# A change to a kernel

A Trainium2 kernel in raw Bass. Each change is traced through the code before it is run; then its result is given, and at the end why.

## The inputs

From the reference program:

~~~python
kernel_name = 'mk_adaln_d1_jaxref_r4_e0b12a'
_drawn_inputs = setup_inputs
def setup_inputs(seed: int=0):
    np.random.seed(seed)
    _w = jnp.asarray
    def _L0_attn_setup():
        import jax, jax.numpy as jnp
        import numpy as np
        key = jax.random.key(seed)
        k1, k2, k3 = jax.random.split(key, 3)
        N, S, D = (8, 512, 256)
        x = jax.random.normal(k1, (N, S, D), dtype=jnp.float32)
        std = np.sqrt(2.0 / D).astype(np.float32)
        w_lhs = jax.random.normal(k2, (1, 1, D), dtype=jnp.float32) * std
        w_rhs = jax.random.normal(k3, (1, 1, D), dtype=jnp.float32) * std
        return {'x': x, 'w_lhs': w_lhs, 'w_rhs': w_rhs}
    _L0_attn_in = _L0_attn_setup()
    def _L0_ffn_setup():
        import jax, jax.numpy as jnp
        import numpy as np
        HIDDEN = 256
        INTER = 1024
        key = jax.random.key(seed)
        k1, k2, k3, k4, k5 = jax.random.split(key, 5)
        hidden_states = jax.random.normal(k1, (4, 512, HIDDEN), dtype=jnp.float32)
        W1 = jax.random.normal(k2, (HIDDEN, INTER), dtype=jnp.float32) * (1.0 / np.sqrt(HIDDEN))
        b1 = jax.random.normal(k3, (INTER,), dtype=jnp.float32) * 0.02
        W2 = jax.random.normal(k4, (INTER, HIDDEN), dtype=jnp.float32) * (1.0 / np.sqrt(INTER))
        b2 = jax.random.normal(k5, (HIDDEN,), dtype=jnp.float32) * 0.02
        return {'hidden_states': hidden_states, 'W1': W1, 'b1': b1, 'W2': W2, 'b2': b2}
    _L0_ffn_in = _L0_ffn_setup()
    _L0_c = _w((lambda *s: np.random.randn(*s).astype(np.float32) * 0.05)(8, 256))
    _L0_wmod = _w((lambda *s: np.random.randn(*s).astype(np.float32) * 0.05)(256, 6 * 256) * 256 ** (-0.5))
    _d = {'L0_attn_x': _L0_attn_in['x'], 'L0_attn_w_lhs': _L0_attn_in['w_lhs'], 'L0_attn_w_rhs': _L0_attn_in['w_rhs'], 'L0_ffn_W1': _L0_ffn_in['W1'], 'L0_ffn_b1': _L0_ffn_in['b1'], 'L0_ffn_W2': _L0_ffn_in['W2'], 'L0_ffn_b2': _L0_ffn_in['b2'], 'L0_c': _L0_c, 'L0_wmod': _L0_wmod}
    _x0 = _d['L0_attn_x']
    _d['L0_attn_x'] = jax.random.normal(jax.random.fold_in(jax.random.key(seed), 1), (8, 1024, 256), dtype=_x0.dtype)
    del _x0
    return _d
def setup_inputs(seed=0):
    import zlib
    import numpy as np
    out = dict(_drawn_inputs(seed))
    spreads = {}
    factors = {'L0_attn_w_lhs': 8.0, 'L0_attn_w_rhs': 8.0, 'L0_ffn_b1': 8.0, 'L0_ffn_b2': 8.0}
    for name, (base, spread) in spreads.items():
        noise = np.random.default_rng([zlib.crc32(name.encode()), seed]).standard_normal(out[name].shape)
        drawn = base * np.exp(spread * noise) if base else spread * noise
        out[name] = jnp.asarray(drawn.astype(out[name].dtype))
    for name, factor in factors.items():
        out[name] = (out[name] * factor).astype(out[name].dtype)
    return out
~~~

## The kernel

This version passes the check below. Parts that the changes do not touch are left out, as marked.

~~~python
from contextlib import ExitStack
import concourse.bass as bass
from concourse import mybir
F32 = mybir.dt.float32
F32R = mybir.dt.float32r
ALU = mybir.AluOpType
ACT = mybir.ActivationFunctionType
P = 128
EPS = 1e-5
STEPS = {
    "pe": """
        F.0- F.1- SC.0 SC.1 SC.2 T2.1- SC.3 SC.4 F.2- SC.5 F.3- F.4- G.0- G.1- SC.6 SC.7 G.2- F.5- G.3- MB.0
# ... lines 13 to 24 left out
    """,
    "pool": """
        N2.1- F.0- F.1- F.2- F.3- XC.0 XC.1 XC.2 F.4- XC.3 F.5- F.6- L1.0+ F.7- F.8- N1.0+ F.9- F.10- F.11-
        F.12- L1.1+ N1.1+ L2.0 F.13- N2.0 F.14- F.15- L2.1
    """,
# ... lines 30 to 63 stand in the diff
    def __init__(self, orders, which, col_base, feature_base):
        suffixes = {"-": "prev", "+": "next"}
        self.steps = {}
        for engine, order in orders.items():
            self.steps[engine] = []
# ... lines 69 to 72 left out
        self.has = which
# ... lines 74 to 86 left out
    def add(name, which, col_base, feature_base, steps=STEPS):
# ... lines 88 to 96 left out
def block_kernel(nc, x, w_lhs, w_rhs, W1, b1, W2, b2, cT, wmod, out):
    NB, ROWS, D = x.shape
    FF = W1.shape[1]
    T = ROWS // P
    DK = D // P
    FT = FF // P
    HR = ROWS // 2
    HT = T // 2
    RING = 3
    VW = D + 2
# ... lines 107 to 110 left out
    PH = phases(NB)
    x_rows = x.rearrange("b (h t p) d -> b h p t d", p=P, h=2)
    out_rows = out.rearrange("b (h t p) d -> b h p t d", p=P, h=2)
    mod_rows = nc.dram_tensor("mod_rows", [NB, 4, D], F32, kind="Internal").ap()
    with ExitStack() as ctx:
        sb = lambda name, shape, dt=F32: ctx.enter_context(nc.sbuf_tensor(name, shape, dt))
        psum = lambda name, shape: ctx.enter_context(nc.psum_tensor(name, shape, F32))
        sem = lambda name: ctx.enter_context(nc.semaphore(name))
        ident = sb("ident", [P, P])
        W1hi, W1lo = sb("W1hi", [P, DK, FF], F32R), sb("W1lo", [P, DK, FF], F32R)
        W2hi, W2lo = sb("W2hi", [P, FT, D], F32R), sb("W2lo", [P, FT, D], F32R)
        b1T, b2T = sb("b1T", [P, FT]), sb("b2T", [P, DK])
# ... lines 123 to 133 stand in the diff
        ln1, ln2 = sb("ln1", [P, HT, D]), sb("ln2", [P, HT, D])
        featT = sb("featT", [P, DK, HR])
        hid = sb("hid", [P, 2, HR])
        hid_hi, hid_lo = sb("hid_hi", [P, RING, HR], F32R), sb("hid_lo", [P, RING, HR], F32R)
        h2hi, h2lo = sb("h2hi", [P, DK, ROWS], F32R), sb("h2lo", [P, DK, ROWS], F32R)
        stats, stats1 = sb("stats", [P, HT, 6]), sb("stats1", [P, HT, 6])
        mv1, nm1, rs1 = sb("mv1", [P, T, 2]), sb("nm1", [P, T]), sb("rs1", [P, T])
        mv2, nm2, rs2 = sb("mv2", [P, T, 2]), sb("nm2", [P, T]), sb("rs2", [P, T])
        var_eps, half_power = sb("var_eps", [P, HT]), sb("half_power", [P, HT])
        row_max = sb("row_max", [P, T])
# ... lines 144 to 151 stand in the diff
        sig1 = hid[:, 1, 64:64 + DK * NB].rearrange("p (k b) -> p k b", b=NB)
        sig2 = hid[:, 1, 128:128 + DK * NB].rearrange("p (k b) -> p k b", b=NB)
        signs = hid[:, 1, 256:256 + 2 * DK * NB].rearrange("p (m k b) -> p m k b", m=2, k=DK)
        mags = hid[:, 1, 320:320 + 2 * DK * NB].rearrange("p (m k b) -> p m k b", m=2, k=DK)
        row_cols = hid[:, 0, 256:256 + NB * 4 * DK]
        by_batch = hid[0:NB * 4 * DK, 0, 384:384 + P]
        score = [psum("score0", [P, ROWS]), psum("score1", [P, ROWS])]
        col = [psum("col0", [P, HR]), psum("col1", [P, HR])]
        acc = psum("acc", [P, 2, 2, D])
        mod_a_ps = score[1][:, 0:2 * DK * NB]
# ... lines 162 to 167 stand in the diff
        mods_stored = sem("mods_stored")
        ln1_in = sem("ln1_in")
        x_in = [sem("x_in0"), sem("x_in1")]
        attn_mod_in, gb_b2_in, gb_in = sem("attn_mod_in"), sem("gb_b2_in"), sem("gb_in")
        stored = [sem("stored0"), sem("stored1")]
        passed = sem("passed")
        const_ready, pool_const = sem("const_ready"), sem("pool_const")
        silu_step, sig_step = sem("silu_step"), sem("sig_step")
        modT_mm, mod_mm, mod_step = sem("modT_mm"), sem("mod_mm"), sem("mod_step")
        row_cols_ready = sem("row_cols_ready")
        modT_ready, mods_ready = sem("modT_ready"), sem("mods_ready")
        w_hi_ready, w_ready = sem("w_hi_ready"), sem("w_ready")
# ... lines 180 to 186 stand in the diff
        ln1_stats, ln1_mv, ln1_eps, ln1_rstd, ln1_done = sem("ln1_stats"), sem("ln1_mv"), sem("ln1_eps"), sem("ln1_rstd"), sem("ln1_done")
        ln2_eps, ln2_rstd, ln2_done = sem("ln2_eps"), sem("ln2_rstd"), sem("ln2_done")
        v_ln, v_hi, v_done = sem("v_ln"), sem("v_hi"), sem("v_done")
        col_done, col_read = sem("col_done"), sem("col_read")
        mod_a_ready, mod_b_ready = sem("mod_a_ready"), sem("mod_b_ready")
        feat_hi, feat_done = sem("feat_hi"), sem("feat_done")
        hid_hi_done, hid_lo_done = sem("hid_hi_done"), sem("hid_lo_done")
        acc_first_done, acc_done, acc_mul, out_done = sem("acc_first_done"), sem("acc_done"), sem("acc_mul"), sem("out_done")
        def wait(eng, semaphore, value):
            if not (isinstance(value, int) and value <= 0):
                eng.wait_ge(semaphore, value)
        def wait_apart(eng, semaphore, value):
            eng.wait_ge(semaphore, value)
            eng.sem_inc(passed, 1)
# ... lines 201 to 207 left out
        block = ctx.enter_context(nc.Block())
        @block.sync
        def _(sp):
            sp.sem_inc(stored[1], 16)
            wmod_rows = wmod.rearrange("(k p) n -> p k n", p=P)
# ... lines 213 to 226 stand in the diff
            def part(b, ph):
                f = b - 1
                if "this" in ph.has:
                    wait(sp, av_read, T * b)
                    sp.dma_start(attn_mod[:].rearrange("p a d -> p (a d)"),
                                 mod_rows[b, 0:2, :].rearrange("a d -> (a d)").partition_broadcast(P)).then_inc(attn_mod_in, 16)
                if "prev" in ph.has:
                    sp.dma_start(gb_all[:], mod_rows[f, 2, :].partition_broadcast(P)).then_inc(gb_in, 16)
                if "this" in ph.has:
                    if ph is not PH["first"]:
# ... lines 237 to 244 stand in the diff
                    sp.dma_start(out_rows[f, 0], x_mlp[:, 0:HT, :]).then_inc(stored[0], 16)
                if "next" in ph.has:
                    sp.wait_ge(col_done, ph.col_base(b) + ph.jobs(COL_JOBS, ("TH", 0)) + DK)
                    sp.dma_start(ln1[:], x_rows[b + 1, 1]).then_inc(ln1_in, 16)
                    sp.wait_ge(xg_done, T // 2 * b + 2)
                    sp.dma_start(x_cur[:, 0:HT, :], x_rows[b + 1, 0]).then_inc(x_in[0], 16)
# ... lines 251 to 263 left out
        def _(pe):
# ... lines 265 to 267 left out
            def modulation_by_feature(parts, modT):
                for n, m in enumerate(parts):
                    for k in range(DK):
                        for kk in range(DK):
                            last = nc.tensor.matmul(modT[:, (n * DK + k) * NB:(n * DK + k + 1) * NB],
# ... lines 273 to 290 stand in the diff
                def second_layer(i):
                    slot, it = i % RING, i % FT
                    pe.wait_ge(hid_hi_done, NF * f + i + 1)
                    if i == 0:
# ... lines 295 to 297 left out
                    for tiles in [range(HT)] if it < FT - 1 else [range(0, 2), range(2, HT)]:
# ... lines 299 to 304 left out
                        for t in tiles:
                            o, lo = acc[:, t // 2, t % 2, :], hid_lo[:, slot, t * P:(t + 1) * P]
                            last = nc.tensor.matmul(o, lo, W2hi[:, it, :], start=False, stop=(it == FT - 1), skip_group_check=True)
                        if tiles[-1] == 1:
                            last.then_inc(acc_first_done, 1)
                    last.then_inc(acc_done, 1)
                for kind, n in ph.steps["pe"]:
# ... lines 312 to 320 stand in the diff
                            pe.wait_ge(sub_done, T * b)
                        else:
                            pe.wait_ge(scores_read, T * b + n - 1)
                        at = first_col[n]
                        for lo_col in range(0, ROWS, HR):
                            start_col = max(at, lo_col)
# ... lines 327 to 337 stand in the diff
                        for i in range(at // P):
                            if i == at // P - 1:
                                pe.wait_ge(scores_read, T * b + i + 1)
                            last = nc.tensor.transpose(score[n % 2][:, i * P:(i + 1) * P], S[:, i, n * P:(n + 1) * P], ident[:])
                        last.then_inc(scores_done, 1)
                    elif kind == "F":
                        half, it = n // FT, n % FT
                        if it == 0:
                            pe.wait_ge(feat_done, features + DK * half)
                        pe.wait_ge(col_read, c - 1)
                        tile, cols = slice(it * P, (it + 1) * P), slice(half * HR, (half + 1) * HR)
                        for kk in range(DK):
                            nc.tensor.matmul(col[cb][:], W1hi[:, kk, tile], h2hi[:, kk, cols], start=(kk == 0), stop=False)
                            nc.tensor.matmul(col[cb][:], W1hi[:, kk, tile], h2lo[:, kk, cols], start=False, stop=False)
                            last = nc.tensor.matmul(col[cb][:], W1lo[:, kk, tile], h2hi[:, kk, cols], start=False, stop=(kk == DK - 1))
# ... lines 353 to 358 stand in the diff
                    elif kind == "MD":
                        pe.wait_ge(row_cols_ready, 1)
# ... lines 361 to 370 stand in the diff
                        for kk in range(DK):
                            wait(pe, col_read, c + kk - 1)
                            for t in range(HT):
                                last = nc.tensor.transpose(col[(cb + kk) % 2][:, t * P:(t + 1) * P], ln[:, t, kk * P:(kk + 1) * P], ident[:])
                            last.then_inc(col_done, 1)
                    elif kind == "MB":
                        if ph is PH["first"]:
                            pe.wait_ge(w_ready, 2)
                        pe.wait_ge(scores_read, T * b + T)
                        for j in range(T):
                            last = nc.tensor.transpose(max_ps[:, j * P:(j + 1) * P], row_max[:, j:j + 1].broadcast_to([P, P]), ident[:])
# ... lines 382 to 397 stand in the diff
            over_batches(pe, part)
        @block.scalar
        def _(act):
            act.wait_ge(c_in, 16)
            nc.scalar.activation(sig, cT_sb, ACT.Exp, scale=-1.0).then_inc(sig_step, 1)
            def part(b, ph):
                f = b - 1
                column, features = ph.col_base(b), ph.feature_base(b)
                for kind, n in ph.steps["act"]:
# ... lines 407 to 409 left out
                    if kind == "F":
# ... lines 411 to 413 left out
                        nc.scalar.activation(hid[:, n % 2, :], col[cb][:], ACT.Relu, bias=b1T[:, n % FT:n % FT + 1]).then_inc(col_read, 1)
                        act.wait_ge(col_read, c + 1)
                        if n >= RING:
                            act.wait_ge(acc_done, NF * f + n - RING + 1)
                        nc.scalar.activation(hid_hi[:, n % RING, :], hid[:, n % 2, :], ACT.Copy).then_inc(hid_hi_done, 1)
                    elif kind in ("TH", "T2"):
# ... lines 420 to 426 stand in the diff
                        for kk in range(DK):
                            act.wait_ge(col_done, c + kk + 1)
                            wait(act, feat_done, q + kk - 1)
                            nc.scalar.activation(featT[:, kk, :], col[(cb + kk) % 2][:], ACT.Identity,
# ... lines 431 to 458 stand in the diff
                        act.wait_ge(sub_done, T * b + n + 1)
# ... lines 460 to 476 stand in the diff
                dve.wait_ge(sig_step, 2)
                V_.reciprocal(sig2, sig1).then_inc(sig_step, 1)
                dve.wait_ge(sig_step, 3)
                V_.tensor_tensor(siluT, cT_sb, sig2, ALU.mult).then_inc(silu_step, 1)
            def modulation_by_feature(first, modT):
                modT = modT.rearrange("p (n b) -> p b n", b=NB)
                for n in range(2):
                    V_.tensor_scalar(mod_cols[:, :, (first + n) * DK:(first + n + 1) * DK], modT[:, :, n * DK:(n + 1) * DK],
                                     1.0 - n, None, ALU.add).then_inc(modT_ready, 1)
# ... lines 486 to 503 left out
            def normalise(out_tiles, in_tiles, nm, rs, h, rstd_done, count, done):
                wait_apart(dve, rstd_done, count)
                for t in range(HT):
                    i = h * HT + t
                    last = V_.tensor_scalar(out_tiles[:, t, :], in_tiles[:, t, :], nm[:, i:i + 1], rs[:, i:i + 1], ALU.add, ALU.mult)
                last.then_inc(done, 1)
            def part(b, ph):
                f = b - 1
                features = ph.feature_base(b)
                for kind, n in ph.steps["dve"]:
                    q = features + ph.jobs(FEATURE_JOBS, (kind, n))
# ... lines 515 to 522 stand in the diff
                    elif kind == "SB":
                        tile = S[:, :, n * P:(n + 1) * P]
                        if n % HT == 0:
                            dve.wait_ge(max_done, 2 * b + n // HT + 1)
# ... lines 527 to 533 stand in the diff
                        e, product = T * b + n + 1, av_ps[n % 2][:, 0:D]
                        dve.wait_ge(av_done, e)
                        V_.reciprocal(inv_sum[:], av_ps[n % 2][:, D:D + 1]).then_inc(inv_ready, 1)
                        dve.wait_ge(inv_ready, e)
                        if n == 0:
                            dve.wait_ge(attn_mod_in, 16 * (b + 1))
                        V_.scalar_tensor_tensor(product, product, inv_sum[:], attn_mod[:, 0, :], ALU.mult, ALU.mult).then_inc(av_scaled, 1)
# ... lines 541 to 554 left out
                    elif kind == "L1":
# ... lines 556 to 559 left out
                        else:
                            dve.wait_ge(ln1_in, 16 * (2 * b + n + 1))
                        for t in range(HT):
                            source = x_cur[:, n * HT + t, :] if ph is PH["before"] else ln1[:, t, :]
                            V_.bn_stats(stats1[:, t, :], source).then_inc(ln1_stats, 1)
                        for t in range(HT):
                            wait_apart(dve, ln1_stats, e + t + 1)
# ... lines 567 to 578 stand in the diff
                        for kk in range(DK):
                            dve.wait_ge(feat_hi, q + kk + 1)
# ... lines 581 to 588 stand in the diff
                                V_.tensor_tensor(h2lo[:, kk, cols], featT[:, kk, :], h2hi[:, kk, cols].bitcast(F32),
                                                 ALU.subtract).then_inc(feat_done, 1)
                    elif kind == "OUT":
                        if n == 0:
                            dve.wait_ge(gb_in, 16 * b)
                            dve.wait_ge(xg_done, T // 2 * b)
                        for a in range(2):
                            if a == 0:
                                dve.wait_ge(acc_first_done, 2 * f + n + 1)
                            else:
                                dve.wait_ge(acc_done, NF * f + FT * (n + 1))
                            V_.tensor_tensor(acc[:, a, :, :], acc[:, a, :, :], gb_all[:].unsqueeze(1).broadcast_to([P, 2, D]),
                                             ALU.mult).then_inc(acc_mul, 1)
                            tiles = slice(n * HT + 2 * a, n * HT + 2 * a + 2)
# ... lines 603 to 624 stand in the diff
                            wait(dve, stored[n // 2], 16 * batch if n == 0 else 32 * batch + 16)
                            dve.wait_ge(gb_b2_in, 16 * (batch + 1))
                        V_.tensor_tensor(x_mlp[:, 2 * n:2 * n + 2, :], x_cur[:, 2 * n:2 * n + 2, :],
                                        gb_b2[:].unsqueeze(1).broadcast_to([P, 2, D]), ALU.add).then_inc(xg_done, 1)
            over_batches(dve, part)
        @block.gpsimd
        def _(pool):
# ... lines 632 to 643 left out
            def normalise(out_tiles, in_tiles, nm, rs, h, rstd_done, count, done):
                wait_apart(pool, rstd_done, count)
                for t in range(HT):
                    i = h * HT + t
                    last = G.tensor_scalar(out_tiles[:, t, :], in_tiles[:, t, :], nm[:, i:i + 1], rs[:, i:i + 1], ALU.add, ALU.mult)
                last.then_inc(done, 1)
            def part(b, ph):
                f = b - 1
                for kind, n in ph.steps["pool"]:
                    if kind == "F":
                        pool.wait_ge(hid_hi_done, NF * f + n + 1)
                        G.tensor_tensor(hid_lo[:, n % RING, :], hid[:, n % 2, :], hid_hi[:, n % RING, :].bitcast(F32),
                                        ALU.subtract).then_inc(hid_lo_done, 1)
                    elif kind == "L1":
                        wait_apart(pool, ln1_mv, HT * (2 * b + 3 + n))
                        statistics(mv1, nm1, rs1, n, ln1_eps, ln1_rstd, 2 * b + 3 + n)
# ... lines 660 to 682 stand in the diff
                    elif kind == "VL":
                        pool.wait_ge(x_in[n], 16 * (b + 1))
# ... lines 685 to 691 stand in the diff
                    elif kind == "XC":
# ... lines 693 to 704 stand in the diff
    import concourse.bacc as bacc
    from concourse.bass_utils import run_bass_kernel_spmd
    def by_feature(v):
        return np.ascontiguousarray(np.asarray(v).reshape(-1, P).T)
# ... lines 709 to 725 left out
~~~

## The check

Each version is built for the chip and then run in the instruction-level simulator with its race detector on. The run must end, and the outputs must be finite and agree with the reference within bounds. A version can fail by a data race, a semaphore race, a deadlock, NaN or inf, wrong values, a read of memory that it has not written, or a refusal by the build. The simulator fills memory that was never written with NaN and refuses most reads of bytes that still belong to an earlier tile.

## Change 1, to the kernel above

~~~diff
--- before.py
+++ after.py
@@ -30,34 +30,32 @@
 }
 BEFORE_STEPS = {
     "pe": """
-        TH.0+ TH.1+
+        MA.0+ T0.0+ SA.0+ T0.1+
     """,
     "act": """
-        L1.0+ TH.0+ TH.1+
+        MA.0+ T0.0+ T0.1+
     """,
     "dve": """
-        L1.0+ SI.0+ L1.1+ MA.0+ N1.1+ TH.0+ TH.1+
+        SI.0+ L1.0+ L1.1+ T0.0+ N0.1+ T0.1+
     """,
     "pool": """
-        L1.0+ N1.0+ L1.1+ TH.0+ TH.1+
+        L1.0+ N0.0+ L1.1+
     """,
 }
 FIRST_STEPS = {
     "pe": """
-        SC.0 SC.1 SC.2 MF.0 SC.3 MD.0 SC.4 SC.5 SC.6 SC.7 MB.0 AV.0 AV.1 TH.0+ AV.2 AV.3 AV.4 TH.1+
+        MF.0 SC.0 SC.1 SC.2 MD.0 SC.3 SC.4 SC.5 SC.6 SC.7 MB.0 TH.0+ AV.0 AV.1 AV.2 AV.3 TH.1+ AV.4
         AV.5 T2.0 AV.6 AV.7
     """,
     "act": """
-        WS.0 V.0 V.1 EX.0 SM.0 EX.1 SM.1 EX.2 EX.3 EX.4 SM.2 SM.3 L1.0+ SM.4 EX.5 EX.6 MC.0 SM.5 EX.7 TH.0+
-        SM.6 TH.1+ SM.7 T2.0
+        WS.0 L1.0+ EX.0 EX.1 EX.2 TH.0+ EX.3 MC.0 EX.4 EX.5 TH.1+ EX.6 EX.7 T2.0
     """,
     "dve": """
-        SC.0 SC.1 SC.2 V.0 MF.0 SC.3 GA.0 SC.4 SC.5 SC.6 SC.7 V.1 SB.0 SB.1 SB.2 SB.3 SB.4 L1.0+ SB.5
-        AV.0 SB.6 SB.7 AV.1 AV.2 L1.1+ AV.3 TH.0+ SM.5 AV.4 TH.1+ AV.5 T2.0 AV.6 AV.7 XG.0 XG.1
+        MF.0 SC.0 SC.1 SC.2 GA.0 SC.3 SC.4 L1.0+ SC.5 SC.6 SC.7 SB.0 SB.1 SB.2 TH.0+ SB.3 AV.0 L1.1+ SB.4
+        AV.1 SB.5 AV.2 SB.6 AV.3 SB.7 TH.1+ AV.4 AV.5 T2.0 AV.6 AV.7 VO.0 XG.0 XG.1
     """,
     "pool": """
-        VL.0 WS.0 VL.1 XC.0 XC.1 XC.2 XC.3 SM.0 SM.1 L1.0+ N1.0+ SM.2 SM.3 SM.4 L1.1+ N1.1+ L2.0 N2.0 SM.6
-        SM.7 L2.1
+        WS.0 L1.0+ N1.0+ XC.0 XC.1 XC.2 XC.3 L1.1+ N1.1+ L2.0 N2.0 L2.1
     """,
 }
 class Phase:
@@ -123,11 +121,18 @@
         wl, wr = sb("wl", [P, DK]), sb("wr", [P, DK])
         mod_cols = sb("mod_cols", [P, NB, 4 * DK])
         mod_a, mod_b = sb("mod_a", [P, 2 * DK]), sb("mod_b", [P, 2 * DK])
+        mod_l, mod_r = sb("mod_l", [P, 2 * DK]), sb("mod_r", [P, 2 * DK])
         attn_mod, gb_b2, gb_all = sb("attn_mod", [P, 2, D]), sb("gb_b2", [P, D]), sb("gb_all", [P, D])
         S = sb("S", [P, T, ROWS])
+        with nc.sbuf_tensor("W1_sb", [P, DK, FF], F32) as W1_sb, nc.sbuf_tensor("W2_sb", [P, FT, D], F32) as W2_sb:
+            pass
         Phi, Plo = sb("Phi", [P, RING, T, P], F32R), sb("Plo", [P, RING, T, P], F32R)
+        with nc.sbuf_tensor("L_first", [P, DK, ROWS], F32) as L_first, nc.sbuf_tensor("R_first", [P, DK, ROWS], F32) as R_first:
+            pass
         Lhi, Llo = sb("Lhi", [P, DK, ROWS], F32R), sb("Llo", [P, DK, ROWS], F32R)
         Rhi, Rlo = sb("Rhi", [P, DK, ROWS], F32R), sb("Rlo", [P, DK, ROWS], F32R)
+        with nc.sbuf_tensor("V_unsplit", [P, T, 2 * VW], F32) as V_unsplit:
+            V_first = V_unsplit[:, :, VW:2 * VW]
         V = sb("V", [P, T, 2 * VW], F32R)
         x_cur = sb("x_cur", [P, T, D])
         x_mlp = sb("x_mlp", [P, T, D])
@@ -144,8 +149,6 @@
         inv_sum = sb("inv_sum", [P, 1])
         wmod_a = S[:, 7, :].rearrange("p (k n) -> p k n", k=DK)
         wmod_b = x_mlp[:].rearrange("p (k m) d -> p k (m d)", k=DK)
-        W1_sb = S[:, 3:5, :]
-        W2_sb = S[:, 5:7, :].rearrange("p a (i d) -> p (a i) d", d=D)
         cT_sb = hid[:, 0, 0:DK * NB].rearrange("p (k b) -> p k b", b=NB)
         siluT = hid[:, 0, 64:64 + DK * NB].rearrange("p (k b) -> p k b", b=NB)
         sig = hid[:, 1, 0:DK * NB].rearrange("p (k b) -> p k b", b=NB)
@@ -162,6 +165,7 @@
         mod_b_ps = acc[:, 0, 0, 0:4 * DK * NB]
         by_batch_ps = acc[0:NB * 4 * DK, 1, 0, 0:P]
         max_ps = score[1]
+        featT_ps = [[acc[:, kk, :, :].rearrange("p a d -> p (a d)") for kk in range(DK)], [col[0][:], col[1][:]]]
         av_ps = [score[0][:, 0:VW], score[0][:, HR:HR + VW]]
         c_in, small_in = sem("c_in"), sem("small_in")
         wmod_a_in, wmod_b_in, w_in = sem("wmod_a_in"), sem("wmod_b_in"), sem("w_in")
@@ -180,7 +184,9 @@
         scores_done, scores_read = sem("scores_done"), sem("scores_read")
         max_done = sem("max_done")
         sub_done, exp_done, phi_done, plo_done = sem("sub_done"), sem("exp_done"), sem("phi_done"), sem("plo_done")
-        plo_pool_done, rhi_done = sem("plo_pool_done"), sem("rhi_done")
+        v_first = [sem("v_first0"), sem("v_first1")]
+        featT_done, l_ready, r_ready = sem("featT_done"), sem("l_ready"), sem("r_ready")
+        mod_l_ready, mod_r_ready = sem("mod_l_ready"), sem("mod_r_ready")
         av_done, av_read, inv_ready = sem("av_done"), sem("av_read"), sem("inv_ready")
         av_scaled, x2_stats, x2_mv = sem("av_scaled"), sem("x2_stats"), sem("x2_mv")
         xc_done, xg_done = sem("xc_done"), sem("xg_done")
@@ -213,14 +219,15 @@
             sp.dma_start(cT_sb, cT.rearrange("(k p) b -> p k b", p=P)).then_inc(c_in, 16)
             sp.dma_start(x_cur[:, 0:HT, :], x_rows[0, 0]).then_inc(x_in[0], 16)
             sp.dma_start(wmod_a, wmod_rows[:, :, 0:2 * D]).then_inc(wmod_a_in, 16)
+            sp.dma_start(x_cur[:, HT:T, :], x_rows[0, 1]).then_inc(x_in[1], 16)
             sp.dma_start(wl[:], w_lhs).then_inc(small_in, 16)
             sp.dma_start(wr[:], w_rhs).then_inc(small_in, 16)
-            sp.dma_start(x_cur[:, HT:T, :], x_rows[0, 1]).then_inc(x_in[1], 16)
             sp.dma_start(wmod_b, wmod_rows[:, :, 2 * D:6 * D]).then_inc(wmod_b_in, 16)
             sp.dma_start(b1T[:], b1).then_inc(small_in, 16)
             sp.dma_start(b2T[:], b2).then_inc(small_in, 16)
-            sp.dma_start(W1_sb, W1.rearrange("(k p) n -> p k n", p=P)).then_inc(w_in, 16)
-            sp.dma_start(W2_sb, W2.rearrange("(i p) d -> p i d", p=P)).then_inc(w_in, 16)
+            sp.dma_start(W1_sb[:], W1.rearrange("(k p) n -> p k n", p=P)).then_inc(w_in, 16)
+            sp.dma_start(W2_sb[:], W2.rearrange("(i p) d -> p i d", p=P)).then_inc(w_in, 16)
+            sp.dma_start(ln1[:], x_rows[1, 0]).then_inc(ln1_in, 16)
             sp.wait_ge(mods_ready, 1)
             sp.dma_start(mod_rows.rearrange("b a (k c) -> (b a k) c", c=P), by_batch).then_inc(mods_stored, 16)
             sp.wait_ge(mods_stored, 16)
@@ -237,8 +244,8 @@
                         sp.wait_ge(xg_done, T // 2 * b)
                         sp.dma_start(x_cur[:, HT:T, :], x_rows[b, 1]).then_inc(x_in[1], 16)
                     sp.dma_start(gb_b2[:], mod_rows[b, 3, :].partition_broadcast(P)).then_inc(gb_b2_in, 16)
-                if "next" in ph.has:
-                    sp.wait_ge(v_done, 2 * b + 2)
+                if "next" in ph.has and ph is not PH["first"]:
+                    sp.wait_ge(v_done, 2 * b)
                     sp.dma_start(ln1[:], x_rows[b + 1, 0]).then_inc(ln1_in, 16)
                 if "prev" in ph.has:
                     sp.wait_ge(out_done, 4 * f + 2)
@@ -273,18 +280,9 @@
                                                     wmod_part(kk, m, k * P, P), siluT[:, kk, :],
                                                     start=(kk == 0), stop=(kk == DK - 1))
                 last.then_inc(modT_mm, 1)
-            pe.wait_ge(silu_step, 1)
-            pe.wait_ge(wmod_a_in, 16)
-            modulation_by_feature((1, 0), mod_a_ps)
-            pool_lo = [n for kind, n in PH["first"].steps["pool"] if kind == "SM"]
-            dve_lo = [n for n in range(T) if n not in pool_lo]
-            def wait_lo(ph, b, n):
-                if ph is not PH["first"]:
-                    pe.wait_ge(plo_done, T * (b - 1) + len(dve_lo) + n + 1)
-                elif n in pool_lo:
-                    pe.wait_ge(plo_pool_done, pool_lo.index(n) + 1)
-                else:
-                    pe.wait_ge(plo_done, dve_lo.index(n) + 1)
+            def keep_busy(count):
+                for _ in range(count):
+                    nc.tensor.matmul(score[0][:, 0:P], ident[:], ident[:], start=True, stop=True)
             def part(b, ph):
                 f = b - 1
                 column, features = ph.col_base(b), ph.feature_base(b)
@@ -312,9 +310,12 @@
                     c = column + ph.jobs(COL_JOBS, (kind, n))
                     cb = ph.jobs(COL_JOBS, (kind, n)) % 2
                     if kind == "SC":
-                        if n == 0:
-                            pe.wait_ge(feat_done, features - DK if ph is PH["first"] else features)
-                            wait(pe, av_read, T * b)
+                        if ph is PH["first"] and n == 0:
+                            pe.wait_ge(l_ready, 2 * DK)
+                            pe.wait_ge(r_ready, 2 * DK)
+                        elif n == 0:
+                            pe.wait_ge(feat_done, features)
+                            pe.wait_ge(av_read, T * b)
                         elif ph is PH["first"] and n == 1:
                             pe.wait_ge(modT_ready, 2)
                         elif n == 1:
@@ -327,11 +328,14 @@
                             width = lo_col + HR - start_col
                             if width <= 0:
                                 continue
-                            if ph is PH["first"] and n == 0 and lo_col > 0:
-                                pe.wait_ge(feat_done, features)
+                            if ph is PH["first"] and n == 0 and lo_col == 0:
+                                continue
                             o = score[n % 2][:, start_col:lo_col + HR]
                             tile, cols = slice(n * P, (n + 1) * P), slice(start_col, lo_col + HR)
                             for kk in range(DK):
+                                if ph is PH["first"]:
+                                    last = nc.tensor.matmul(o, L_first[:, kk, tile], R_first[:, kk, cols], start=(kk == 0), stop=(kk == DK - 1))
+                                    continue
                                 nc.tensor.matmul(o, Lhi[:, kk, tile], Rhi[:, kk, cols], start=(kk == 0), stop=False)
                                 nc.tensor.matmul(o, Lhi[:, kk, tile], Rlo[:, kk, cols], start=False, stop=False)
                                 last = nc.tensor.matmul(o, Llo[:, kk, tile], Rhi[:, kk, cols], start=False, stop=(kk == DK - 1))
@@ -353,6 +357,26 @@
                         last.then_inc(col_done, 1)
                     elif kind == "G":
                         second_layer(n)
+                    elif kind == "MA":
+                        pe.wait_ge(pool_const, 2)
+                        keep_busy(12)
+                        pe.wait_ge(silu_step, 1)
+                        pe.wait_ge(wmod_a_in, 16)
+                        modulation_by_feature((1, 0), mod_a_ps)
+                        keep_busy(4)
+                    elif kind == "T0":
+                        pe.wait_ge(v_first[n], HT)
+                        for kk in range(DK):
+                            for t in range(HT):
+                                last = nc.tensor.transpose(featT_ps[n][kk][:, t * P:(t + 1) * P], V_first[:, n * HT + t, kk * P:(kk + 1) * P], ident[:])
+                            last.then_inc(featT_done, 1)
+                        if n == 0:
+                            keep_busy(6)
+                    elif kind == "SA":
+                        pe.wait_ge(l_ready, DK)
+                        pe.wait_ge(r_ready, DK)
+                        for kk in range(DK):
+                            nc.tensor.matmul(score[0][:, 0:HR], L_first[:, kk, 0:P], R_first[:, kk, 0:HR], start=(kk == 0), stop=(kk == DK - 1))
                     elif kind == "MF":
                         pe.wait_ge(wmod_b_in, 16)
                         modulation_by_feature((4, 3, 2, 5), mod_b_ps)
@@ -361,10 +385,8 @@
                         nc.tensor.transpose(by_batch_ps, row_cols, ident[:]).then_inc(mod_mm, 1)
                     elif kind in ("TH", "T2"):
                         if kind == "TH":
-                            pe.wait_ge(ln1_done, 2 * (b + 1) + n + 1)
-                            ln = ln2 if ph is PH["before"] and n == 1 else ln1
-                            if ph is PH["before"] and n == 0:
-                                pe.wait_ge(pool_const, 2)
+                            pe.wait_ge(ln1_done, 2 * b + n + 1)
+                            ln = ln1
                         else:
                             pe.wait_ge(ln2_done, 2 * (b if n == 0 else f) + n + 1)
                             ln = ln2
@@ -382,16 +404,22 @@
                             if j % HT == HT - 1:
                                 last.then_inc(max_done, 1)
                     elif kind == "AV":
-                        pe.wait_ge(phi_done, T * b + n + 1)
-                        if n == 0:
-                            pe.wait_ge(v_done, 2 * b + 2)
                         if n >= 2:
                             pe.wait_ge(av_read, T * b + n - 1)
                         slot, o = n % RING, av_ps[n % 2]
+                        if ph is PH["first"]:
+                            pe.wait_ge(exp_done, n + 1)
+                            for t in range(T):
+                                last = nc.tensor.matmul(o, S[:, t, n * P:(n + 1) * P], V_first[:, t, :], start=(t == 0), stop=(t == T - 1))
+                            last.then_inc(av_done, 1)
+                            continue
+                        pe.wait_ge(phi_done, T * (b - 1) + n + 1)
+                        if n == 0:
+                            pe.wait_ge(v_done, 2 * b)
                         for t in range(T):
                             nc.tensor.matmul(o, Phi[:, slot, t, :], V[:, t, 0:VW], start=(t == 0), stop=False)
                             nc.tensor.matmul(o[:, 0:D], Phi[:, slot, t, :], V[:, t, VW:VW + D], start=False, stop=False)
-                        wait_lo(ph, b, n)
+                        pe.wait_ge(plo_done, T * (b - 1) + n + 1)
                         for t in range(T):
                             last = nc.tensor.matmul(o, Plo[:, slot, t, :], V[:, t, VW:2 * VW], start=False, stop=(t == T - 1))
                         last.then_inc(av_done, 1)
@@ -420,7 +448,7 @@
                         half = n
                         mod = mod_a if kind == "TH" else mod_b
                         if kind == "TH":
-                            act.wait_ge(mod_a_ready, b + 2)
+                            act.wait_ge(mod_a_ready, b + 1)
                         else:
                             act.wait_ge(mod_b_ready, (b if n == 0 else f) + 1)
                         cols = slice(half * HR, (half + 1) * HR)
@@ -431,28 +459,42 @@
                                                  scale=mod[:, kk:kk + 1], bias=mod[:, DK + kk:DK + kk + 1]).then_inc(col_read, 1)
                             act.wait_ge(col_read, c + kk + 1)
                             if kind == "TH":
-                                last = nc.scalar.activation(Lhi[:, kk, cols], featT[:, kk, :], ACT.Copy, scale=wl[:, kk:kk + 1])
-                                if ph is not PH["before"]:
-                                    last = nc.scalar.activation(Rhi[:, kk, cols], featT[:, kk, :], ACT.Copy, scale=wr[:, kk:kk + 1])
-                                last.then_inc(feat_hi, 1)
+                                nc.scalar.activation(Lhi[:, kk, cols], featT[:, kk, :], ACT.Copy, scale=wl[:, kk:kk + 1])
+                                nc.scalar.activation(Rhi[:, kk, cols], featT[:, kk, :], ACT.Copy, scale=wr[:, kk:kk + 1]).then_inc(feat_hi, 1)
                             else:
                                 nc.scalar.activation(h2hi[:, kk, cols], featT[:, kk, :], ACT.Copy).then_inc(feat_hi, 1)
                     elif kind == "WS":
                         act.wait_ge(w_in, 32)
-                        nc.scalar.activation(W1hi[:], W1_sb, ACT.Copy).then_inc(w_hi_ready, 1)
-                        nc.scalar.activation(W2hi[:], W2_sb, ACT.Copy).then_inc(w_hi_ready, 1)
+                        nc.scalar.activation(W1hi[:], W1_sb[:], ACT.Copy).then_inc(w_hi_ready, 1)
+                        nc.scalar.activation(W2hi[:], W2_sb[:], ACT.Copy).then_inc(w_hi_ready, 1)
                     elif kind == "L1" and n == 0:
-                        if ph is PH["before"]:
-                            act.wait_ge(modT_ready, 2)
-                            act.wait_ge(small_in, 64)
                         nc.scalar.activation(mod_a[:], mod_cols[:, b + 1, 0:2 * DK], ACT.Copy).then_inc(mod_a_ready, 1)
+                    elif kind == "MA":
+                        act.wait_ge(modT_mm, 1)
+                        modT = mod_a_ps.rearrange("p (n b) -> p b n", b=NB)
+                        nc.scalar.activation(mod_cols[:, :, 0:DK], modT[:, :, 0:DK], ACT.Identity, bias=1.0).then_inc(modT_ready, 1)
+                        nc.scalar.activation(mod_cols[:, :, DK:2 * DK], modT[:, :, DK:2 * DK], ACT.Copy).then_inc(modT_ready, 1)
+                        act.wait_ge(modT_ready, 2)
+                        act.wait_ge(small_in, 64)
+                        for kk in range(DK):
+                            nc.scalar.activation(mod_l[:, kk::DK], mod_cols[:, 0, kk:2 * DK:DK], ACT.Copy, scale=wl[:, kk:kk + 1]).then_inc(mod_l_ready, 1)
+                    elif kind == "T0":
+                        cols = slice(n * HR, (n + 1) * HR)
+                        if n == 0:
+                            act.wait_ge(mod_l_ready, DK)
+                        for kk in range(DK):
+                            act.wait_ge(featT_done, n * DK + kk + 1)
+                            if kk == 1:
+                                act.wait_ge(r_ready, n * DK + 1)
+                            nc.scalar.activation(L_first[:, kk, cols], featT_ps[n][kk], ACT.Identity,
+                                                 scale=mod_l[:, kk:kk + 1], bias=mod_l[:, DK + kk:DK + kk + 1]).then_inc(l_ready, 1)
                     elif kind == "MC":
                         if ph is PH["first"]:
                             act.wait_ge(modT_ready, 4)
                         nc.scalar.activation(mod_b[:], mod_cols[:, b, 2 * DK:4 * DK], ACT.Copy).then_inc(mod_b_ready, 1)
                     elif kind == "V":
-                        act.wait_ge(v_ln, HT * (2 * b + n + 1))
-                        wait(act, av_done, T * b)
+                        act.wait_ge(v_ln, HT * (2 * b + n - 1))
+                        act.wait_ge(av_done, T * b)
                         nc.scalar.activation(V[:, n * HT:(n + 1) * HT, VW:VW + D], ln1[:], ACT.Copy).then_inc(v_hi, 1)
                     elif kind == "EX":
                         tile = S[:, :, n * P:(n + 1) * P]
@@ -460,17 +502,15 @@
                         nc.scalar.activation(tile, tile, ACT.Exp).then_inc(exp_done, 1)
                     elif kind == "SM":
                         act.wait_ge(exp_done, T * b + n + 1)
-                        wait(act, av_done, T * b + max(n - RING + 1, 0))
+                        act.wait_ge(av_done, T * b + max(n - RING + 1, 0))
                         nc.scalar.activation(Phi[:, n % RING, :, :], S[:, :, n * P:(n + 1) * P], ACT.Copy).then_inc(phi_done, 1)
             over_batches(act, part)
         @block.vector
         def _(dve):
             V_ = nc.vector
             V_.memset(half_power[:], -0.5).then_inc(const_ready, 1)
-            V_.memset(V[:, :, D:D + 1].bitcast(F32), 1.0)
-            V_.memset(V[:, :, D + 1:VW].bitcast(F32), 0.0)
-            V_.memset(V[:, :, VW + D:VW + D + 1].bitcast(F32), 1.0)
-            V_.memset(V[:, :, VW + D + 1:2 * VW].bitcast(F32), 0.0)
+            V_.memset(V_first[:, :, D:D + 1], 1.0)
+            V_.memset(V_first[:, :, D + 1:VW], 0.0).then_inc(const_ready, 1)
             def silu():
                 dve.wait_ge(sig_step, 1)
                 V_.tensor_scalar(sig1, sig, 1.0, None, ALU.add).then_inc(sig_step, 1)
@@ -515,8 +555,6 @@
                     if kind == "SC":
                         if ph is PH["first"] and n == 7:
                             dve.wait_ge(modT_mm, 1)
-                        if ph is PH["first"] and n in (3, 5):
-                            dve.wait_ge(w_ready, 1 if n == 3 else 2)
                         dve.wait_ge(scores_done, T * b + n + 1)
                         V_.tensor_scalar(S[:, n, :], score[n % 2][:], 1.0, None, ALU.mult, ALU.max,
                                          accum_out=row_max[:, n:n + 1]).then_inc(scores_read, 1)
@@ -527,7 +565,7 @@
                         most = max_ps[:, n * P:(n + 1) * P].unsqueeze(1).broadcast_to([P, T, P])
                         V_.tensor_tensor(tile, tile, most, ALU.subtract).then_inc(sub_done, 1)
                     elif kind == "SM":
-                        dve.wait_ge(phi_done, T * b + n + 1)
+                        dve.wait_ge(phi_done, T * (b - 1) + n + 1)
                         V_.tensor_tensor(Plo[:, n % RING, :, :], S[:, :, n * P:(n + 1) * P],
                                          Phi[:, n % RING, :, :].bitcast(F32), ALU.subtract).then_inc(plo_done, 1)
                     elif kind == "AV":
@@ -567,12 +605,27 @@
                             V_.bn_aggr(mv1[:, n * HT + t, :], stats1[:, t, :]).then_inc(ln1_mv, 1)
                     elif kind == "SI":
                         silu()
-                    elif kind == "MA":
-                        dve.wait_ge(modT_mm, 1)
-                        modulation_by_feature(0, mod_a_ps)
+                    elif kind == "N0":
+                        dve.wait_ge(ln1_rstd, n + 1)
+                        for i in range(n * HT, (n + 1) * HT):
+                            V_.tensor_scalar(V_first[:, i, 0:D], x_cur[:, i, :], mv1[:, i, 0:1], rs1[:, i:i + 1], ALU.subtract, ALU.mult).then_inc(v_first[n], 1)
+                    elif kind == "T0":
+                        cols = slice(n * HR, (n + 1) * HR)
+                        if n == 0:
+                            dve.wait_ge(modT_ready, 2)
+                            dve.wait_ge(small_in, 64)
+                            V_.tensor_tensor(mod_r[:].rearrange("p (n k) -> p n k", k=DK), mod_cols[:, 0, 0:2 * DK].rearrange("p (n k) -> p n k", k=DK),
+                                             wr[:].unsqueeze(1).broadcast_to([P, 2, DK]), ALU.mult).then_inc(mod_r_ready, 1)
+                            dve.wait_ge(mod_r_ready, 1)
+                        for kk in (1, 0):
+                            dve.wait_ge(featT_done, n * DK + kk + 1)
+                            if kk == 0:
+                                dve.wait_ge(l_ready, n * DK + 1)
+                            V_.tensor_scalar(R_first[:, kk, cols], featT_ps[n][kk], mod_r[:, kk:kk + 1], mod_r[:, DK + kk:DK + kk + 1],
+                                             ALU.mult, ALU.add).then_inc(r_ready, 1)
                     elif kind == "V":
                         tiles = slice(n * HT, (n + 1) * HT)
-                        dve.wait_ge(v_hi, 2 * b + n + 1)
+                        dve.wait_ge(v_hi, 2 * b + n - 1)
                         V_.tensor_tensor(V[:, tiles, 0:D], ln1[:], V[:, tiles, VW:VW + D].bitcast(F32), ALU.subtract).then_inc(v_done, 1)
                     elif kind in ("TH", "T2"):
                         cols = slice(n * HR, (n + 1) * HR)
@@ -581,8 +634,6 @@
                             if kind == "TH":
                                 V_.scalar_tensor_tensor(Llo[:, kk, cols], featT[:, kk, :], wl[:, kk:kk + 1],
                                                         Lhi[:, kk, cols].bitcast(F32), ALU.mult, ALU.subtract)
-                                if ph is PH["before"]:
-                                    dve.wait_ge(rhi_done, n * DK + kk + 1)
                                 V_.scalar_tensor_tensor(Rlo[:, kk, cols], featT[:, kk, :], wr[:, kk:kk + 1],
                                                         Rhi[:, kk, cols].bitcast(F32), ALU.mult, ALU.subtract).then_inc(feat_done, 1)
                             else:
@@ -603,22 +654,20 @@
                             dve.wait_ge(acc_mul, 4 * f + 2 * n + a + 1)
                             V_.tensor_tensor(x_mlp[:, tiles, :], acc[:, a, :, :], x_mlp[:, tiles, :], ALU.add).then_inc(out_done, 1)
                     elif kind == "N1":
-                        if ph is PH["before"]:
-                            if n == 1:
-                                dve.wait_ge(ln1_done, 1)
-                            out_tiles, in_tiles = (ln1, ln2)[n], x_cur[:, n * HT:(n + 1) * HT, :]
-                        else:
-                            out_tiles = in_tiles = ln1
-                        normalise(out_tiles, in_tiles, nm1, rs1, n, ln1_rstd, 2 * b + 3 + n, ln1_done)
+                        normalise(ln1, ln1, nm1, rs1, n, ln1_rstd, 2 * b + 3 + n, ln1_done)
                     elif kind == "VL":
                         dve.wait_ge(x_in[n], 16 * (b + 1))
                         if n == 0:
                             wait_apart(dve, feat_done, ph.feature_base(b))
                         else:
-                            wait_apart(dve, v_done, 2 * b + 1)
+                            wait_apart(dve, v_done, 2 * b - 1)
                         for t in range(HT):
                             i = n * HT + t
                             V_.tensor_scalar(ln1[:, t, :], x_cur[:, i, :], nm1[:, i:i + 1], rs1[:, i:i + 1], ALU.add, ALU.mult).then_inc(v_ln, 1)
+                    elif kind == "VO":
+                        for half in range(2):
+                            V_.memset(V[:, :, half * VW + D:half * VW + D + 1].bitcast(F32), 1.0)
+                            V_.memset(V[:, :, half * VW + D + 1:(half + 1) * VW].bitcast(F32), 0.0)
                     elif kind == "XG":
                         batch = b if n < 2 else f
                         if n in (0, 2):
@@ -660,23 +709,16 @@
                     elif kind == "L2":
                         wait_apart(pool, x2_mv, T * b + HT * (n + 1))
                         statistics(mv2, nm2, rs2, n, ln2_eps, ln2_rstd, 2 * b + n + 1)
-                    elif kind == "TH":
-                        pool.wait_ge(small_in, 64)
-                        for kk in range(DK):
-                            pool.wait_ge(col_read, n * DK + kk + 1)
-                            G.tensor_scalar(Rhi[:, kk, n * HR:(n + 1) * HR], featT[:, kk, :], wr[:, kk:kk + 1], 0.0, ALU.mult, ALU.add).then_inc(rhi_done, 1)
+                    elif kind == "N0":
+                        pool.wait_ge(ln1_rstd, n + 1)
+                        for i in range(n * HT, (n + 1) * HT):
+                            G.tensor_scalar(V_first[:, i, 0:D], x_cur[:, i, :], mv1[:, i, 0:1], rs1[:, i:i + 1], ALU.subtract, ALU.mult).then_inc(v_first[n], 1)
                     elif kind == "WS":
-                        for i, (lo, hi, both) in enumerate(((W1lo, W1hi, W1_sb), (W2lo, W2hi, W2_sb))):
+                        for i, (lo, hi, both) in enumerate(((W1lo, W1hi, W1_sb[:]), (W2lo, W2hi, W2_sb[:]))):
                             pool.wait_ge(w_hi_ready, i + 1)
                             G.tensor_tensor(lo[:], both, hi[:].bitcast(F32), ALU.subtract).then_inc(w_ready, 1)
                     elif kind == "N1":
-                        if ph is PH["before"]:
-                            if n == 1:
-                                pool.wait_ge(ln1_done, 1)
-                            out_tiles, in_tiles = (ln1, ln2)[n], x_cur[:, n * HT:(n + 1) * HT, :]
-                        else:
-                            out_tiles = in_tiles = ln1
-                        normalise(out_tiles, in_tiles, nm1, rs1, n, ln1_rstd, 2 * b + 3 + n, ln1_done)
+                        normalise(ln1, ln1, nm1, rs1, n, ln1_rstd, 2 * b + 3 + n, ln1_done)
                     elif kind == "N2":
                         batch = b if n == 0 else f
                         normalise(ln2, x_cur[:, n * HT:(n + 1) * HT, :], nm2, rs2, n, ln2_rstd, 2 * batch + n + 1, ln2_done)
@@ -685,7 +727,7 @@
                         if n == 0:
                             wait_apart(pool, feat_done, ph.feature_base(b))
                         else:
-                            wait_apart(pool, v_done, 2 * b + 1)
+                            wait_apart(pool, v_done, 2 * b - 1)
                         for t in range(HT):
                             i = n * HT + t
                             G.tensor_scalar(ln1[:, t, :], x_cur[:, i, :], nm1[:, i:i + 1], rs1[:, i:i + 1], ALU.add, ALU.mult).then_inc(v_ln, 1)
@@ -693,12 +735,11 @@
                         if n == 0:
                             pool.wait_ge(attn_mod_in, 16 * (b + 1))
                         pair = x_cur[:, 2 * n:2 * n + 2, :]
-                        pool.wait_ge(v_ln, HT * (2 * b + n // 2 + 1))
+                        if ph is PH["first"]:
+                            pool.wait_ge(v_first[n // 2], HT)
+                        else:
+                            pool.wait_ge(v_ln, HT * (2 * b + n // 2 - 1))
                         G.tensor_tensor(pair, pair, attn_mod[:, 1:2, :].broadcast_to([P, 2, D]), ALU.add).then_inc(xc_done, 1)
-                    elif kind == "SM":
-                        pool.wait_ge(phi_done, T * b + n + 1)
-                        G.tensor_tensor(Plo[:, n % RING, :, :], S[:, :, n * P:(n + 1) * P],
-                                        Phi[:, n % RING, :, :].bitcast(F32), ALU.subtract).then_inc(plo_pool_done, 1)
             over_batches(pool, part)
 def kernel(L0_attn_x, L0_attn_w_lhs, L0_attn_w_rhs, L0_ffn_W1, L0_ffn_b1, L0_ffn_W2, L0_ffn_b2, L0_c, L0_wmod):
     import numpy as np
~~~

### Trace

1. Hunks in order.
- Step tables: "before" gets MA, T0, SA, N0; "first" loses V, VL, SM, gains VO.0.
- New `mod_l`, `mod_r`. `W1_sb`/`W2_sb`, `L_first`/`R_first`, `V_unsplit` open in `with` blocks that close at once, just before `Phi`/`Plo`, `Lhi`/`Llo`, `V`.
- `featT_ps`: half 0 in `acc[:, kk]`, half 1 in `col[kk]`.
- New semaphores `v_first`, `featT_done`, `l_ready`, `r_ready`, `mod_l_ready`, `mod_r_ready`.
- SP: `ln1` load of batch 1 moves to the preamble; `v_done` wait 2b.
- PE: `keep_busy` into `score[0][:, 0:P]`; batch 0 uses plain F32 matmuls; counts rebased.
- ACT, DVE, pool: MA, T0, N0, VO bodies; `V` memsets moved; `w_ready` waits in DVE SC removed; pool SM and TH removed.

2. Sizes: T=8, DK=2, FT=8, HR=512, HT=4, VW=258. Bytes per partition: `W1_sb`+`W2_sb` 8192+8192 lie over `Phi` (12288) and the first 4096 of `Plo`, if freed space is reused. `L_first`, `R_first` (8192 each) lie over `Lhi`, `Llo`. `V_unsplit` (16512) matches `V`. The overlays add no space; `mod_l`, `mod_r` hold 32 bytes. How the allocator places them is not printed.

3. Weights over `Phi`/`Plo`. Last readers are ACT WS and pool WS. First `Phi` write is ACT SM of b=1, behind `exp_done`. PE MB.0 of "first" waits `w_ready` 2, so both pool subtracts have ended before MB.0, and SB, EX follow through `max_done`, `sub_done`. The removed `w_ready` waits guarded `S[:, 3:7]`, which holds no weights now. Closed by `pe.wait_ge(w_ready, 2)`.

4. `L_first`/`R_first` over `Lhi`/`Llo`. Readers are PE SA and SC.0 to SC.7. ACT TH.0+ writes `Lhi` after `col_done` from PE TH.0+, which PE issues after SC.7 and MB.0. The Trainium skill, TensorE: Matmul & The Clock Gate, states that matmuls finish in program order, so that increment covers the SC reads. DVE's `Llo` write waits on `feat_hi`, later still.

5. T0 bank sharing. n=0: PE increments `featT_done` to 1 (acc bank 0), 2 (acc bank 1). DVE takes kk=1 first at `featT_done` 2, `r_ready` becomes 1. ACT takes kk=0 at `featT_done` 1, `l_ready` becomes 1. ACT kk=1 waits `r_ready` 1, DVE kk=0 waits `l_ready` 1, so no bank is read by both at once and there is no cycle. n=1: DVE kk=1 at `featT_done` 4 gives `r_ready` 3; ACT kk=0 gives `l_ready` 3; the cross waits are n·DK+1=3. Each semaphore has one incrementing engine. SA waits 2 and 2, SC.0 waits 4 and 4, which are the totals.

6. Does PE MF.0 race the T0 readers? It writes `mod_b_ps` in acc bank 0 with only a `wmod_b_in` wait, but SA.0 earlier on PE waited `l_ready` 2 and `r_ready` 2, the last reads of `acc`. MD's `by_batch_ps` comes later. PE TH.0+ overwrites `col` after SC.0's waits of 4. All three are ordered.

7. SA and SC.0. SA fills `score[0][:, 0:512]` with `start` at kk=0, replacing the `keep_busy` data in that bank. SC.0 skips `lo_col == 0` and writes columns 512 to 1023, the second bank; its `scores_done` increment covers SA by matmul order. `keep_busy` reads `ident` after `pool_const` 2. `score[1]` holds `mod_a_ps`; SC.1 waits `modT_ready` 2, the two ACT increments. DVE MF.0 adds to `modT_ready` only after PE MF, which follows SA, hence ACT's `l_ready`, hence ACT's two increments.

8. `v_first`. Pool N0.0 brings `v_first[0]` to 4, DVE N0.1 brings `v_first[1]` to 4; PE T0 and pool XC wait HT=4. `mv1` is ordered through `ln1_mv` and `ln1_rstd`. The DVE memsets of `V_first[:, :, 256:258]` precede N0.1, whose increments lead to PE. `const_ready` now reaches 2 from DVE alone; its waiter is left out.

9. Rebased counts. `ln1_done`: N1.0+ and N1.1+ of b=0 give 1, 2; TH waits 2·0+n+1. `mod_a_ready`: first increment is ACT L1.0+ of b=0, TH waits 1. `v_ln` at b=1: V.0 waits 4·(2−1)=4, V.1 waits 8; b=7, n=1 waits 56 = 7·8. `v_hi`: 1, 2 at b=1. `v_done`: PE waits 2 at b=1, 14 at b=7; SP waits 2b. `phi_done`, `plo_done`: n+1 at b=1, 56 at b=7, n=7. `ln1_in` keeps two loads per phase, the first now in the preamble, so 16 and 32 at b=0. They agree.

10. VO.0 against the AV matmuls. Those read `V_first[:, t, :]`, the upper halves of the `V` bytes. DVE AV.7 waits `av_done` 8 and VO.0 follows it, so the overwrite comes after every read. ACT V.0 of b=1 waits `av_done` 8 too.

11. Who writes columns D and D+1 under the name `V` before PE reads them? VO.0 writes `V[:, :, 256:258]` and `V[:, :, 514:516]`; the memsets carry no increment. PE AV.0 of b=1 reads `V[:, t, 0:VW]` after `v_done` 2, incremented by DVE V.1, later on the same queue than VO.0. The Trainium skill, PSUM — Partial Sum Buffer, gives the VectorE queue as strict FIFO. `V[:, tiles, 0:D]` comes from DVE V, `VW:VW+D` from ACT V. Every column read has a writer.

12. Neighbours of VO.0 on DVE. The four memsets hit disjoint columns. The second-half memsets rewrite bytes last written by the opening `V_first` memsets, a same-engine write after write with many waits between. XG.0 touches other tensors.

13. Same-engine reads on ACT. MA waits `modT_ready` 2 before reading `mod_cols`; T0 waits `mod_l_ready` 2. L1.0+ of "first" reads `mod_cols[:, 1]` after that earlier wait. DVE waits `mod_r_ready` 1. AV in "first" reads `S` after `exp_done` n+1; DVE SC.0 of b=1 rewrites `S` after PE's `av_read` 8.

14. Operand legality. `mod_l[:, kk::DK]` and `mod_cols[:, 0, kk:4:2]` both have 2 elements. Pool N0 is SBUF only. DVE T0 has one PSUM input. F32 matmuls write 512 or 258 columns inside a bank. `bias=1.0` with `ACT.Identity` is an immediate, which the Trainium skill, ScalarE: Activation LUTs, lists as allowed. Both operands of each new matmul are F32.

15. Values. `mod_cols[0:DK]` is scale+1 and `[DK:2DK]` the shift, matching `1.0 - n`. `mod_l` = mod·`wl` gives (x·scale+shift)·`wl`; `mod_r[:, n·DK+k]` multiplies by `wr[:, k]`. N0 computes (x−mean)·rstd. The ones column sits at `V_first[:, :, D]`, summed into `av_ps[:, D]`.

16. Weighing. No traced step leads to a certain fault. Open points are the left-out lines (`COL_JOBS`, `FEATURE_JOBS`, phase bases, DVE L1 head, "before" `x_in` waits) and the use of tensors after their `with` closes, which the printed lines do not settle. The riskiest new accesses are the overlay writes, `Lhi` over `L_first` and VO.0 over `V_first`, closed by `act.wait_ge(col_done, c + kk + 1)` and `dve.wait_ge(av_done, e)` at e=8. The version is expected to pass.

Verdict before the run: it passes the check (chance of passing: 62 in 100).

### Result

The version passed the check.

## Why change 1 passed

A near version read memory that it had not written, or went out of bounds:

~~~text
RuntimeError: Attempt to read data for sbuf tensor V_unsplit (id: 34) accessed memory that's potentially conflicting with
  - V (line 114, 
~~~

From that version to this one:

~~~diff
--- before.py
+++ after.py
@@ -53,5 +53,5 @@
     "dve": """
         MF.0 SC.0 SC.1 SC.2 GA.0 SC.3 SC.4 L1.0+ SC.5 SC.6 SC.7 SB.0 SB.1 SB.2 TH.0+ SB.3 AV.0 L1.1+ SB.4
-        AV.1 SB.5 AV.2 SB.6 AV.3 SB.7 TH.1+ AV.4 AV.5 T2.0 AV.6 AV.7 XG.0 XG.1
+        AV.1 SB.5 AV.2 SB.6 AV.3 SB.7 TH.1+ AV.4 AV.5 T2.0 AV.6 AV.7 VO.0 XG.0 XG.1
     """,
     "pool": """
@@ -510,8 +510,6 @@
             V_ = nc.vector
             V_.memset(half_power[:], -0.5).then_inc(const_ready, 1)
-            V_.memset(V[:, :, D:D + 1].bitcast(F32), 1.0)
-            V_.memset(V[:, :, D + 1:VW].bitcast(F32), 0.0)
-            V_.memset(V[:, :, VW + D:VW + D + 1].bitcast(F32), 1.0)
-            V_.memset(V[:, :, VW + D + 1:2 * VW].bitcast(F32), 0.0)
+            V_.memset(V_first[:, :, D:D + 1], 1.0)
+            V_.memset(V_first[:, :, D + 1:VW], 0.0).then_inc(const_ready, 1)
             def silu():
                 dve.wait_ge(sig_step, 1)
@@ -667,4 +665,8 @@
                             i = n * HT + t
                             V_.tensor_scalar(ln1[:, t, :], x_cur[:, i, :], nm1[:, i:i + 1], rs1[:, i:i + 1], ALU.add, ALU.mult).then_inc(v_ln, 1)
+                    elif kind == "VO":
+                        for half in range(2):
+                            V_.memset(V[:, :, half * VW + D:half * VW + D + 1].bitcast(F32), 1.0)
+                            V_.memset(V[:, :, half * VW + D + 1:(half + 1) * VW].bitcast(F32), 0.0)
                     elif kind == "XG":
                         batch = b if n < 2 else f
~~~

The easiest place to break is the overlay of `V_unsplit` and `V` on the same SBUF bytes. In "first", PE's AV matmuls read `V_first[:, t, :]`, all 258 columns, including 256 (ones) and 257 (zero). The rule comes from the check and the message: the simulator refuses most reads of bytes that still belong to another tensor.

The near version filled those columns only under the name `V`: `V_.memset(V[:, :, VW + D:VW + D + 1].bitcast(F32), 1.0)` and the memset after it cover columns 514 and 515, which are `V_first` columns 256 and 257. N0 writes only `0:D`. The message names `V_unsplit` as read and `V` as the conflict; the reader is likely PE AV.0 of "first".

This version writes them as `V_.memset(V_first[:, :, D:D + 1], 1.0)` and `V_.memset(V_first[:, :, D + 1:VW], 0.0)`, so every column read has a writer under its own name. The `V` fills move to VO.0, which follows DVE AV.7 and its `dve.wait_ge(av_done, e)` at e=8, after the last read of `V_first`. PE reads `V` at b=1 only after `pe.wait_ge(v_done, 2 * b)`.

If `V` overlays `V_unsplit` exactly, those bytes held 1.0 and 0.0 in the near version too, so on a chip it would likely have computed the same values (not run).

The trace in hindsight. Steps 8, 10 and 11 decided it: writers of columns 256 and 257 under both names, and VO.0 behind `av_done` 8. One statement in step 14 is false: the new F32 matmuls do not all write 512 or 258 columns, since `keep_busy` writes 128 (`score[0][:, 0:P]`) and SC writes `lo_col + HR - start_col`. Each output still stays inside one bank.

Several steps rested on left-out lines: step 2 on allocator placement; step 3 on "first `Phi` write is ACT SM of b=1"; steps 9 and 11 on the steady-state order (one increment per V and SM step, DVE running V.1); step 13 on the increments of `av_read` (the wait `pe.wait_ge(av_read, T * b)` is printed, the increments are not). The near version's message confirms that `V_unsplit` and `V` conflict. The pass settles, for the simulator, the doubts about using tensors after their `with` closes, the phase bases and the `x_in` waits.

To carry over. When a change lays a second tensor name over the same SBUF bytes, check that every column read under each name, constant columns included, is first written under that name. Check also that the later name's writes wait for the last read of the earlier one.
